# A change to a kernel

A Trainium2 kernel in raw Bass. Each change is traced through the code before it is run; then its result is given, and at the end why.

## The inputs

The reference program's inputs, by name, type and shape:

~~~text
x: float32 [12500, 32]
src: int32 [400000]
dst: int32 [400000]
edge_attr_16: float32 [400000, 16]
edge_attr_2: float32 [400000, 2]
L0_gnn_attn_w: float32 [64]
L1_gnn_Wf1: float32 [80, 64]
L1_gnn_bf1: float32 [64]
L1_gnn_Wf2: float32 [64, 64]
L1_gnn_bf2: float32 [64]
L1_gnn_Wn1: float32 [64, 64]
L1_gnn_bn1: float32 [64]
L1_gnn_Wn2: float32 [64, 32]
L1_gnn_bn2: float32 [32]
L2_gnn_weight: float32 [25, 32, 32]
L2_gnn_root_weight: float32 [32, 32]
L2_gnn_bias: float32 [32]
L3_gnn_W: float32 [64, 32]
L3_gnn_b: float32 [32]
~~~

## The kernel

This version passes the check below. Parts that the changes do not touch are left out, as marked.

~~~python
from contextlib import ExitStack
import numpy as np
import concourse.bass as bass
from concourse import mybir
F32 = mybir.dt.float32
I32 = mybir.dt.int32
I16 = mybir.dt.int16
ALU = mybir.AluOpType
ACT = mybir.ActivationFunctionType
AX = mybir.AxisListType.X
P = 128
N = 12500
E = 400000
D = 32
NB = -(-N // P)
NP = NB * P
TPC = 4
CE = P * TPC
RING = 4
CH = -(-E // (CE * RING)) * RING
EP = CH * CE
IT = CH // RING
EA = 16
FH = 64
HW = FH + 1
# ... lines 26 to 37 left out
def build(nc, t):
    with ExitStack() as top:
# ... lines 40 to 55 left out
        pe_went_on, dve_went_on, sp_went_on = (sem(top, n) for n in ("pe_went_on", "dve_went_on", "sp_went_on"))
        def went_on(eng, signal):
            eng.sem_inc(signal, 1)
        ranges_dram = nc.dram_tensor("ranges_dram", (CH, 4), I32, kind="Internal").ap()
        x_gathered = nc.dram_tensor("x_gathered", (CH, P, TPC * D), F32, kind="Internal").ap()
        flow_rows = nc.dram_tensor("flow_rows", (NP, 2 * FH), F32, kind="Internal").ap()
        flow_sums = [nc.dram_tensor(f"flow_sums{j}", (TR, HW), F32, kind="Internal").ap() for j in range(TPC)]
        spline_sums = [nc.dram_tensor(f"spline_sums{j}", (TR, D), F32, kind="Internal").ap() for j in range(TPC)]
        x3_rows = nc.dram_tensor("x3_rows", (NP, D), F32, kind="Internal").ap()
        src_chunks = t["src"].rearrange("(c p j) -> c p j", p=P, j=TPC)
# ... lines 66 to 70 left out
        acc = sbuf(top, "acc", [P, NB, HW])
# ... lines 72 to 75 left out
        ident = sbuf(top, "ident", [P, P])
# ... lines 77 to 85 left out
        def load_range(eng, c, r):
# ... lines 87 to 96 stand in the diff
                    eng.reg_add(visits_seen[eng.engine], visits_seen[eng.engine], 1)
                    visit(b, eng.snap(visits_seen[eng.engine]))
# ... lines 99 to 104 left out
        def one_hot(out, c, b):
            return nc.vector.tensor_tensor(
                out, iota[:, bass.ds(b * P, P)].unsqueeze(1).to_broadcast([P, TPC, P]),
                cols(dst_col, c, TPC).unsqueeze(2).to_broadcast([P, TPC, P]), ALU.is_equal)
# ... lines 109 to 127 stand in the diff
        with ExitStack() as ctx:
            dst_int = sbuf(ctx, "dst_int", [P, CH, TPC], I32)
# ... lines 130 to 195 left out
        with ExitStack() as layer0:
# ... lines 197 to 200 left out
            with ExitStack() as ctx:
# ... lines 202 to 211 left out
                idx_in, rows_in, src_in, kept = (sems(ctx, n) for n in ("a_idx_in", "a_rows_in", "a_src_in", "a_kept"))
                ready, used, weighed, logit = (sem(ctx, n) for n in ("a_ready", "a_used", "a_weighed", "a_logit"))
                spread, masked_ok, max_ok, folded = (sem(ctx, n) for n in ("a_spread", "a_masked", "a_max", "a_folded"))
                extra, tick = sem(ctx, "a_extra"), sem(ctx, "a_tick")
                with nc.Block() as block:
# ... lines 217 to 267 stand in the diff
                        dve.sem_inc(folded, 2)
# ... lines 269 to 275 left out
                        def take_max(r):
                            return dve.tensor_tensor_reduce(out=masked[:], in0=ps[r % 2][:], in1=mask[:, r % 2, :],
                                                            scale=1.0, scalar=-BIG, op0=ALU.add, op1=ALU.max,
                                                            accum_out=top_s[:, 0:1])
# ... lines 280 to 296 stand in the diff
                            dve.wait_ge(spread, c + 1)
                            went_on(dve, dve_went_on)
                            take_max(r).then_inc(max_ok, 1)
                            dve.wait_ge(max_ok, c + 1)
                            fold(first_block(dve, r)).then_inc(ready, 1)
                            def visit(b, k):
                                dve.wait_ge(ready, c + 2)
                                mask_out(r, b).then_inc(extra, 1)
                                dve.reg_add(visits_added, visits_added, 1)
                                dve.wait_ge(extra, dve.snap(visits_added))
                                went_on(dve, dve_went_on)
                                take_max(r).then_inc(extra, 1)
                                dve.reg_add(visits_added, visits_added, 1)
                                dve.wait_ge(extra, dve.snap(visits_added))
                                fold(b).then_inc(extra, 1)
                                dve.reg_add(visits_added, visits_added, 1)
                                dve.wait_ge(extra, dve.snap(visits_added))
                            further_blocks(dve, r, visit)
                            dve.wait_ge(ready, c + 2)
                            dve.sem_inc(folded, 1)
                            dve.sem_inc(used, 1)
# ... lines 318 to 336 left out
            with ExitStack() as ctx:
# ... lines 338 to 348 left out
                rows_in, dst_in = sems(ctx, "b_rows_in"), sems(ctx, "b_dst_in")
# ... lines 350 to 352 left out
                used, onT_ok, on_ok, got, lin_ok, logit_ok, shift_ok, exp_ok, H_ok, summed, added, x_ready, x_done, \
                    x_added = (sem(ctx, n) for n in names)
# ... lines 355 to 366 stand in the diff
                                         x_gathered[c]).then_inc(rows_in[r], 16)
# ... lines 368 to 377 stand in the diff
                        def read(r, b, start):
# ... lines 379 to 383 left out
                        def add_up(out, r):
                            for j in range(TPC):
# ... lines 386 to 392 stand in the diff
                            def visit(b, k):
# ... lines 394 to 405 stand in the diff
                            further_blocks(pe, r, visit)
                        staggered(pe, (0, read_nodes), (2, sum_first), (3, sum_further))
                    @block.vector
                    def _(dve):
                        dve.reg_mov(visits_seen[dve.engine], 0)
                        dve.reg_mov(visits_added, 0)
                        dve.sem_inc(used, RING)
                        dve.sem_inc(dst_used, RING)
# ... lines 414 to 456 stand in the diff
            mean, var = small[:, 0, :], small[:, 1, :]
            dve.tensor_reduce(mean, X[:], AX, ALU.add).then_inc(step, 1)
# ... lines 459 to 461 left out
            dve.tensor_tensor(X[:], X[:], mean.unsqueeze(2).to_broadcast([P, NB, D]), ALU.subtract).then_inc(step, 1)
# ... lines 463 to 560 left out
        with ExitStack() as ctx:
# ... lines 562 to 590 left out
            with nc.Block() as block:
                @block.sync
                def _(sp):
                    sp.wait_ge(w_zero, 1)
                    for j in range(TPC):
                        for h in range(2):
                            sp.dma_start(w_c[j * EA:(j + 1) * EA, j, h, :],
                                         t["L1_gnn_Wf1"][2 * D:, :]).then_inc(w_in, 16)
# ... lines 599 to 607 stand in the diff
                            went_on(sp, sp_went_on)
                        sp.dma_start(idx[:, r, :], src_chunks[c]).then_inc(idx_in[r], 16)
# ... lines 610 to 629 stand in the diff
                                drained)
# ... lines 631 to 645 stand in the diff
                                       ACT.Relu).then_inc(H_ok, 1)
                    act.wait_ge(ones_ok, 2)
                    staggered(act, (0, keep_attrT), (1, give_back), (0, hidden))
                @block.tensor
                def _(pe):
                    pe.reg_mov(visits_seen[pe.engine], 0)
                    pe.wait_ge(w_in, 16 * 4 * TPC)
                    def read(r, b):
                        for j in range(TPC):
                            last = pe.matmul(ps_h[r % 2][:, j * P:(j + 1) * P], onT[:, r % 2, j * P:(j + 1) * P],
# ... lines 656 to 658 left out
                    def add_up(out, r):
                        for j in range(TPC):
# ... lines 661 to 671 stand in the diff
                        pe.wait_ge(H_ok, c + 1)
                        add_up(ps_s[r % 2], r).then_inc(summed, 1)
                        for j in range(TPC):
# ... lines 675 to 681 stand in the diff
                        pe.wait_ge(onT_ok, c + 1)
                        read(r, first_block(pe, r)).then_inc(got, 1)
                        def visit(b, k):
# ... lines 685 to 694 stand in the diff
                        further_blocks(pe, r, visit)
                    staggered(pe, (0, turn_attr), (1, sum_first), (0, before_relu), (2, sum_further))
                @block.vector
                def _(dve):
                    dve.memset(w_c[:], 0.0).then_inc(w_zero, 1)
                    dve.memset(attr[:], 1.0).then_inc(ones_ok, 1)
                    dve.memset(H[:], 1.0).then_inc(ones_ok, 1)
# ... lines 702 to 713 stand in the diff
                        dve.wait_ge(same_ok, c + 1)
                        dve.tensor_tensor(earlier[:], same[:, r, :, :],
                                          below[:].unsqueeze(1).to_broadcast([P, TPC, P]),
# ... lines 717 to 726 stand in the diff
                                                 op1=ALU.mult).then_inc(moved, 1)
                        dve.wait_ge(moved, c + 1)
# ... lines 729 to 740 stand in the diff
# ... lines 741 to 829 left out
        with ExitStack() as ctx:
# ... lines 831 to 861 left out
            w_in, pseudo_in, place_ok, apart_ok, abs_ok, hat_ok, onT_ok, same_ok, got, U_ok, turned, UT_ok, V_ok, \
                VB_ok, msg_ok, dsummed, back_ok, x_ready, x_done, tick, done, knots_ok = (sem(ctx, n) for n in names)
            w_rows = t["L2_gnn_weight"].rearrange("(k1 k0) i o -> k0 i k1 o", k0=KS)
            with nc.Block() as block:
                @block.sync
                def _(sp):
# ... lines 868 to 887 stand in the diff
                def _(pool):
# ... lines 889 to 895 stand in the diff
                    staggered(pool, (0, put))
# ... lines 897 to 915 stand in the diff
                        act.copy(back[:, r, :, :], ps_d[:, 0:TPC * D].rearrange("p (j f) -> p j f", j=TPC)
                                 ).then_inc(back_ok, 1)
                    act.sem_inc(back_ok, 1)
                    staggered(act, (0, hats), (1, keep_UT), (3, give_back))
                @block.tensor
                def _(pe):
                    pe.reg_mov(visits_seen[pe.engine], 0)
                    pe.sem_inc(V_ok, 2)
                    pe.sem_inc(dsummed, RING)
                    pe.wait_ge(w_in, 16 * KS)
                    def read(r, b, start):
                        for j in range(TPC):
                            last = pe.matmul(ps_g[:, j * D:(j + 1) * D], onT[:, r % 2, j * P:(j + 1) * P],
# ... lines 929 to 935 stand in the diff
                            o = ps_v[r % 2][:, j * VW:j * VW + KS * D]
                            pe.matmul(o, U_lo[:, r % 2, j * P:(j + 1) * P], w_lo[:].rearrange("k a o -> k (a o)"),
                                      start=True, stop=False)
# ... lines 939 to 952 stand in the diff
                        def visit(b, k):
# ... lines 954 to 960 stand in the diff
                        for j in range(TPC):
                            last = pe.matmul(ps_d[:, j * D:(j + 1) * D], same[:, r, j, :], msg[:, r % 2, j, :],
                                             start=True, stop=True)
                        last.then_inc(dsummed, 1)
                    staggered(pe, (2, by_weights), (1, turn_U), (0, read_nodes), (3, sum_same))
                @block.vector
                def _(dve):
                    dve.memset(one[:], 1.0).then_inc(knots_ok, 1)
# ... lines 969 to 996 stand in the diff
                                          .rearrange("p j (k o) -> p j k o", k=KS),
                                          hat[:, r, :, 1, :].unsqueeze(3).to_broadcast([P, TPC, KS, D]),
                                          ALU.mult).then_inc(VB_ok, 1)
                        dve.wait_ge(VB_ok, c + 1)
# ... lines 1001 to 1009 stand in the diff
# ... lines 1010 to 1085 left out
        with ExitStack() as ctx:
# ... lines 1087 to 1091 left out
            idx_in, rows_in = (sems(ctx, n) for n in ("g_idx", "g_rows"))
            names = ("g_on", "g_sum", "g_added", "g_xr", "g_xd", "g_xa", "g_tick", "g_done")
            on_ok, summed, added, x_ready, x_done, x_added, tick, done = (sem(ctx, n) for n in names)
# ... lines 1095 to 1111 stand in the diff
                    def add_up(out, r):
                        for j in range(TPC):
# ... lines 1114 to 1126 stand in the diff
                        further_blocks(pe, r, visit)
                    staggered(pe, (0, sum_first), (1, sum_further))
                @block.vector
                def _(dve):
                    dve.reg_mov(visits_seen[dve.engine], 0)
# ... lines 1132 to 1145 stand in the diff
            tmp = sbuf(ctx, "tmp3", [P, NB, D])
# ... lines 1147 to 1157 left out
            with nc.Block() as block:
# ... lines 1159 to 1186 left out
                def _(dve):
# ... lines 1188 to 1195 left out
                    with dve.Fori(0, NS) as k:
                        xb = X[:, bass.ds(k * GB, GB), :]
                        dve.tensor_copy(xs[:, :, 0:D], xb)
                        dve.tensor_copy(xs[:, :, D:], tmp[:, bass.ds(k * GB, GB), :]).then_inc(xs_ok, 1)
# ... lines 1200 to 1202 left out
                        dve.tensor_tensor(xb, xb, h[:], ALU.add).then_inc(x_ok, 1)
# ... lines 1204 to 1211 stand in the diff
                                bass.IndirectOffsetOnAxis(ap=idx[:, r, j:j + 1], axis=0)).then_inc(rows_in[r], 16)
def scatter(pool, c, r, scattered, tables, uniq_idx, slot, tick, drained):
    for j in range(TPC):
        if not (isinstance(c, int) and c == 0):
            pool.wait_ge(scattered[j], c * 16)
# ... lines 1217 to 1237 stand in the diff
    import concourse.bacc as bacc
# ... lines 1239 to 1241 left out
    for name, rows, fill in (("x", NP, 0), ("src", EP, NP - 1), ("dst", EP, NP - 1), ("edge_attr_16", EP, 0),
                             ("edge_attr_2", EP, 0)):
# ... lines 1244 to 1255 left out
~~~

## The check

Each version is built for the chip and then run in the instruction-level simulator with its race detector on. The run must end, and the outputs must be finite and agree with the reference within bounds. A version can fail by a data race, a semaphore race, a deadlock, NaN or inf, wrong values, a read of memory that it has not written, or a refusal by the build. The simulator fills memory that was never written with NaN and refuses most reads of bytes that still belong to an earlier tile.

## Change 1, to the kernel above

~~~diff
--- before.py
+++ after.py
@@ -87,10 +87,12 @@
             eng.load(visit_regs[eng.engine][r], ranges[0:1, bass.ds(c * 4, 2)])
         def first_block(eng, r):
             return eng.snap(visit_regs[eng.engine][r][0], min_val=0, max_val=NB - 1)
-        def further_blocks(eng, r, visit):
+        def further_blocks(eng, r, visit, signal=None, value=None):
             first, last = visit_regs[eng.engine][r]
-            went_on(eng, dve_went_on if eng is nc.vector else pe_went_on)
             with eng.If_lt(first, last):
+                if signal is not None:
+                    eng.wait_ge(signal, value)
+                    went_on(eng, dve_went_on)
                 begin = eng.snap(first, min_val=0, max_val=NB - 2)
                 end = eng.snap(last, min_val=1, max_val=NB - 1)
                 with eng.Fori(begin + 1, end + 1) as b:
@@ -109,19 +111,19 @@
         def add_to_block(b, width, sums):
             a = acc[:, bass.ds(b, 1), 0:width].rearrange("p o f -> p (o f)")
             return nc.vector.tensor_tensor(a, a, sums, ALU.add)
-        def add_further(r, c, width, on, ps_x, x_ready, x_done, x_added):
+        def add_further(r, c, width, on, ps_x, x_ready, x_done, x_added, added):
             def visit(b, k):
                 one_hot(on[:, r, :, :], c, b).then_inc(x_ready, 1)
                 nc.vector.wait_ge(x_done, k)
                 nc.vector.reg_add(visits_added, visits_added, 1)
                 add_to_block(b, width, ps_x[:, 0:width]).then_inc(x_added, 1)
                 nc.vector.wait_ge(x_added, nc.vector.snap(visits_added))
-            further_blocks(nc.vector, r, visit)
-        def read_further(r, onT, dst_row, x_ready, x_done):
+            further_blocks(nc.vector, r, visit, added, c + 3)
+        def read_further(r, c, onT, dst_row, x_ready, x_done, got):
             def visit(b, k):
                 one_hot_T(onT[:, r % 2, :], dst_row[:, r, :], b).then_inc(x_ready, 1)
                 nc.vector.wait_ge(x_done, k)
-            further_blocks(nc.vector, r, visit)
+            further_blocks(nc.vector, r, visit, got, c + 1)
         def same_src(out, src_row, src_col):
             return nc.vector.tensor_tensor(out, src_row.rearrange("q (p j) -> q j p", j=TPC),
                                            src_col.unsqueeze(2).to_broadcast([P, TPC, P]), ALU.is_equal)
@@ -217,51 +219,40 @@
                     @block.sync
                     def _(sp):
                         sp.dma_start(w_att[:], t["L0_gnn_attn_w"].partition_broadcast(P)).then_inc(w_loaded, 16)
-                        def load(i, r, reused):
-                            c = i * RING + r
-                            if reused:
+                        def load(c, u, r):
+                            if reused(c):
                                 sp.wait_ge(used, c - RING + 1)
                                 went_on(sp, sp_went_on)
-                                sp.wait_ge(kept[r], i * 16)
+                                sp.wait_ge(kept[r], came(u - RING, 1))
                                 went_on(sp, sp_went_on)
                             sp.dma_start(idx[:, r, :], src_chunks[c]).then_inc(idx_in[r], 16)
                             sp.dma_start(dst_row[:, r, :], dst_rows[c].to_broadcast([P, CE])).then_inc(src_in[r], 16)
-                        for r in range(RING):
-                            load(0, r, False)
-                        with sp.Fori(1, IT) as i:
-                            for r in range(RING):
-                                load(i, r, True)
+                        staggered(sp, (0, load))
                         for r in range(RING):
                             sp.wait_ge(kept[r], 16 * IT)
                     @block.gpsimd
                     def _(pool):
-                        with pool.Fori(0, IT) as i:
-                            for r in range(RING):
-                                pool.wait_ge(idx_in[r], i * 16 + 16)
-                                pool.sem_inc(tick, 1)
-                                for j in range(TPC):
-                                    pool.indirect_dma_start(
-                                        rows[:, r, j, :], None, t["x"],
-                                        bass.IndirectOffsetOnAxis(ap=idx[:, r, j:j + 1], axis=0)).then_inc(rows_in[r], 16)
+                        def fetch(c, u, r):
+                            gather(pool, u, r, idx_in, lambda r, j: rows[:, r, j, :], t["x"], idx, rows_in, tick)
+                        staggered(pool, (0, fetch))
                     @block.scalar
                     def _(act):
-                        with act.Fori(0, IT) as i:
-                            for r in range(RING):
-                                act.wait_ge(rows_in[r], i * (16 * TPC) + 16 * TPC)
-                                act.dma_start(x_gathered[i * RING + r],
-                                              rows[:, r, :, :].rearrange("p j f -> p (j f)")).then_inc(kept[r], 16)
+                        def keep(c, u, r):
+                            act.wait_ge(rows_in[r], came(u, TPC))
+                            act.dma_start(x_gathered[c],
+                                          rows[:, r, :, :].rearrange("p j f -> p (j f)")).then_inc(kept[r], 16)
+                        staggered(act, (0, keep))
                     @block.tensor
                     def _(pe):
-                        with pe.Fori(0, IT) as i:
-                            for r in range(RING):
-                                c = i * RING + r
-                                pe.wait_ge(logit, c + 1)
-                                pe.wait_ge(folded, c + 1)
-                                for j in range(TPC):
-                                    last = pe.matmul(ps[r % 2][:, j * P:(j + 1) * P],
-                                                     s_col[:, r, j:j + 1].to_broadcast([P, P]), ident[:],
-                                                     start=True, stop=True)
-                                last.then_inc(spread, 1)
+                        def spread_out(c, u, r):
+                            pe.wait_ge(logit, c + 1)
+                            pe.wait_ge(folded, c + 1)
+                            for j in range(TPC):
+                                last = pe.matmul(ps[r % 2][:, j * P:(j + 1) * P],
+                                                 s_col[:, r, j:j + 1].to_broadcast([P, P]), ident[:],
+                                                 start=True, stop=True)
+                            last.then_inc(spread, 1)
+                        staggered(pe, (0, spread_out))
                     @block.vector
                     def _(dve):
                         dve.reg_mov(visits_seen[dve.engine], 0)
@@ -280,17 +271,17 @@
                         def fold(b):
                             m = s_max[:, bass.ds(b, 1)]
                             return dve.tensor_tensor(m, m, top_s[:, 0:1], ALU.max)
-                        def weigh(c, i, r):
-                            dve.wait_ge(rows_in[r], i * (16 * TPC) + 16 * TPC)
+                        def weigh(c, u, r):
+                            dve.wait_ge(rows_in[r], came(u, TPC))
                             dve.tensor_tensor(xw[:, r % 2, :, :], rows[:, r, :, :],
                                               w_att[:, 0:D].unsqueeze(1).to_broadcast([P, TPC, D]),
                                               ALU.mult).then_inc(weighed, 1)
                             load_range(dve, c, r)
-                            dve.wait_ge(src_in[r], i * 16 + 16)
+                            dve.wait_ge(src_in[r], came(u, 1))
                             mask_out(r, first_block(dve, r)).then_inc(masked_ok, 1)
                             dve.wait_ge(weighed, c + 1)
                             dve.tensor_reduce(s_col[:, r, :], xw[:, r % 2, :, :], AX, ALU.add).then_inc(logit, 1)
-                        def maxima(c, i, r):
+                        def maxima(c, u, r):
                             dve.wait_ge(logit, c + 1)
                             dve.tensor_copy(cols(s_src, c, TPC), s_col[:, r, :])
                             dve.wait_ge(masked_ok, c + 1)
@@ -355,12 +346,12 @@
                 with nc.Block() as block:
                     @block.sync
                     def _(sp):
-                        def load_dst(c, i, r):
+                        def load_dst(c, u, r):
                             sp.wait_ge(dst_used, c + 1)
                             went_on(sp, sp_went_on)
                             sp.dma_start(dst_row[:, r, :],
                                          dst_rows[c].to_broadcast([P, CE])).then_inc(dst_in[r], 16)
-                        def load_rows(c, i, r):
+                        def load_rows(c, u, r):
                             sp.wait_ge(used, c + 1)
                             went_on(sp, sp_went_on)
                             sp.dma_start(rows[:, r, :, :].rearrange("p j f -> p (j f)"),
@@ -368,10 +359,10 @@
                         staggered(sp, (0, load_dst), (2, load_rows))
                     @block.scalar
                     def _(act):
-                        with act.Fori(0, IT) as i:
-                            for r in range(RING):
-                                act.wait_ge(shift_ok, i * RING + r + 1)
-                                act.activation(H[:, r, :, D], shifted[:, r % 2, :], ACT.Exp).then_inc(exp_ok, 1)
+                        def exponentials(c, u, r):
+                            act.wait_ge(shift_ok, c + 1)
+                            act.activation(H[:, r, :, D], shifted[:, r % 2, :], ACT.Exp).then_inc(exp_ok, 1)
+                        staggered(act, (0, exponentials))
                     @block.tensor
                     def _(pe):
                         pe.reg_mov(visits_seen[pe.engine], 0)
@@ -386,7 +377,7 @@
                                 last = pe.matmul(out[:, 0:D + 1], on[:, r, j, :], H[:, r, j, :],
                                                  start=j == 0, stop=j == TPC - 1)
                             return last
-                        def read_nodes(c, i, r):
+                        def read_nodes(c, u, r):
                             load_range(pe, c, r)
                             pe.wait_ge(onT_ok, c + 1)
                             read(r, first_block(pe, r), True).then_inc(got, 1)
@@ -394,12 +385,12 @@
                                 pe.wait_ge(x_ready, k)
                                 read(r, b, False).then_inc(x_done, 1)
                             further_blocks(pe, r, visit)
-                        def sum_first(c, i, r):
+                        def sum_first(c, u, r):
                             pe.wait_ge(added, c + 1)
                             pe.wait_ge(on_ok, c + 1)
                             pe.wait_ge(H_ok, c + 1)
                             add_up(ps_s[r % 2], r).then_inc(summed, 1)
-                        def sum_further(c, i, r):
+                        def sum_further(c, u, r):
                             def visit(b, k):
                                 pe.wait_ge(x_ready, k)
                                 add_up(ps_x, r).then_inc(x_done, 1)
@@ -414,43 +405,42 @@
                         dve.sem_inc(added, 2)
                         def pair(r):
                             return ps_g[r % 2][:, 0:2 * TPC].rearrange("p (j k) -> p j k", k=2)
-                        def linear(c, i, r):
+                        def linear(c, u, r):
                             dve.wait_ge(got, c + 1)
                             dve.tensor_tensor(lin[:, r % 2, :], pair(r)[:, :, 0], cols(s_src, c, TPC),
                                               ALU.add).then_inc(lin_ok, 1)
-                        def by_node(c, i, r):
+                        def by_node(c, u, r):
                             load_range(dve, c, r)
-                            dve.wait_ge(dst_in[r], i * 16 + 16)
+                            dve.wait_ge(dst_in[r], came(u, 1))
                             one_hot_T(onT[:, r % 2, :], dst_row[:, r, :], first_block(dve, r)).then_inc(onT_ok, 1)
-                        def leaky(c, i, r):
+                        def leaky(c, u, r):
                             dve.wait_ge(lin_ok, c + 1)
                             dve.scalar_tensor_tensor(out=logits[:, r % 2, :], in0=lin[:, r % 2, :], scalar=SLOPE,
                                                      in1=lin[:, r % 2, :], op0=ALU.mult,
                                                      op1=ALU.max).then_inc(logit_ok, 1)
-                        def by_edge(c, i, r):
+                        def by_edge(c, u, r):
                             one_hot(on[:, r, :, :], c, first_block(dve, r)).then_inc(on_ok, 1)
-                        def shift(c, i, r):
+                        def shift(c, u, r):
                             dve.wait_ge(logit_ok, c + 1)
                             dve.tensor_tensor(shifted[:, r % 2, :], logits[:, r % 2, :], pair(r)[:, :, 1],
                                               ALU.subtract).then_inc(shift_ok, 1)
-                        def weigh(c, i, r):
+                        def weigh(c, u, r):
                             dve.wait_ge(exp_ok, c + 1)
-                            dve.wait_ge(rows_in[r], i * 16 + 16)
+                            dve.wait_ge(rows_in[r], came(u, 1))
                             dve.tensor_tensor(H[:, r, :, 0:D], rows[:, r, :, :],
                                               H[:, r, :, D:D + 1].to_broadcast([P, TPC, D]),
                                               ALU.mult).then_inc(H_ok, 1)
-                        def further_nodes(c, i, r):
-                            dve.wait_ge(got, c + 1)
-                            read_further(r, onT, dst_row, x_ready, x_done)
+                        def further_nodes(c, u, r):
+                            read_further(r, c, onT, dst_row, x_ready, x_done, got)
+                            dve.wait_ge(onT_ok, c + 1)
                             dve.sem_inc(dst_used, 1)
-                        def rows_done(c, i, r):
+                        def rows_done(c, u, r):
                             dve.wait_ge(H_ok, c + 1)
                             dve.sem_inc(used, 1)
-                        def add(c, i, r):
+                        def add(c, u, r):
                             dve.wait_ge(summed, c + 1)
                             add_to_block(first_block(dve, r), D + 1, ps_s[r % 2][:, 0:D + 1]).then_inc(added, 1)
-                            dve.wait_ge(added, c + 3)
-                            add_further(r, c, D + 1, on, ps_x, x_ready, x_done, x_added)
+                            add_further(r, c, D + 1, on, ps_x, x_ready, x_done, x_added, added)
                         staggered(dve, (1, linear), (0, by_node), (1, leaky), (0, by_edge), (1, shift), (2, weigh),
                                   (0, further_nodes), (2, rows_done), (3, add))
         def layernorm_dve(dve, tmp, small, step, v, root_ok, root_from):
@@ -599,9 +589,8 @@
                             sp.dma_start(w_c[TPC * EA:, j, h, :],
                                          t["L1_gnn_bf1"].unsqueeze(0)).then_inc(w_in, 16)
                     sp.wait_ge(ones_ok, 2)
-                    def load(i, r, reused):
-                        c = i * RING + r
-                        if reused:
+                    def load(c, u, r):
+                        if reused(c):
                             sp.wait_ge(done, c - RING + 1)
                             went_on(sp, sp_went_on)
                             sp.wait_ge(pre_ok, c - RING + 1)
@@ -610,20 +599,16 @@
                         sp.dma_start(dst_row[:, r, :], dst_rows[c].to_broadcast([P, CE])).then_inc(edges_in[r], 16)
                         sp.dma_start(attr[:, r, 0:TPC * EA], attr_chunks[c]).then_inc(edges_in[r], 16)
                         sp.dma_start(src_row[:, r, :], src_rows[c].to_broadcast([P, CE])).then_inc(edges_in[r], 16)
-                    for r in range(RING):
-                        load(0, r, False)
-                    with sp.Fori(1, IT) as i:
-                        for r in range(RING):
-                            load(i, r, True)
+                    staggered(sp, (0, load))
                     for j in range(TPC):
                         sp.wait_ge(scattered[j], 16 * CH)
                 @block.gpsimd
                 def _(pool):
                     pool.sem_inc(drained, RING - 1)
-                    def fetch(c, i, r):
-                        gather(pool, i, r, idx_in, lambda r, j: rows[:, r, j * 2 * FH:(j + 1) * 2 * FH], flow_rows,
+                    def fetch(c, u, r):
+                        gather(pool, u, r, idx_in, lambda r, j: rows[:, r, j * 2 * FH:(j + 1) * 2 * FH], flow_rows,
                                idx, rows_in, tick)
-                    def put(c, i, r):
+                    def put(c, u, r):
                         pool.wait_ge(back_ok, c + 1)
                         pool.wait_ge(uniq_ok, c + 1)
                         scatter(pool, c, r, scattered, flow_sums, uniq_idx, lambda r, j: back[:, r, j, :], tick,
@@ -631,15 +616,15 @@
                     staggered(pool, (0, fetch), (LAG, put))
                 @block.scalar
                 def _(act):
-                    def keep_attrT(c, i, r):
+                    def keep_attrT(c, u, r):
                         act.wait_ge(turned, c + 1)
                         act.copy(attrT[:, r % 2, :], ps_t[0:TPC * EA + 1, 0:P]).then_inc(attrT_ok, 1)
-                    def give_back(c, i, r):
+                    def give_back(c, u, r):
                         act.wait_ge(dsummed, c + 1)
                         act.wait_ge(drained, c + 1)
                         act.copy(back[:, r, :, :], ps_d[r % 2][:, 0:TPC * HW].rearrange("p (j f) -> p j f", j=TPC)
                                  ).then_inc(back_ok, 1)
-                    def hidden(c, i, r):
+                    def hidden(c, u, r):
                         act.wait_ge(pre_ok, c + 1)
                         act.activation(H[:, r, :, :, 0:FH],
                                        ps_h[r % 2][:].rearrange("p (j h f) -> p j h f", j=TPC, h=2),
@@ -661,11 +646,11 @@
                             last = pe.matmul(out[:, 0:HW], on[:, r, j, :], H[:, r, j, 0, :],
                                              start=j == 0, stop=j == TPC - 1)
                         return last
-                    def turn_attr(c, i, r):
+                    def turn_attr(c, u, r):
                         load_range(pe, c, r)
-                        pe.wait_ge(edges_in[r], i * 48 + 48)
+                        pe.wait_ge(edges_in[r], came(u, 3))
                         pe.transpose(ps_t[0:TPC * EA + 1, 0:P], attr[:, r, :], ident[:]).then_inc(turned, 1)
-                    def sum_first(c, i, r):
+                    def sum_first(c, u, r):
                         pe.wait_ge(added, c + 1)
                         pe.wait_ge(on_ok, c + 1)
                         pe.wait_ge(same_ok, c + 1)
@@ -675,7 +660,7 @@
                             last = pe.matmul(ps_d[r % 2][:, j * HW:(j + 1) * HW], same[:, r, j, :],
                                              H[:, r, j, 1, :], start=True, stop=True)
                         last.then_inc(dsummed, 1)
-                    def before_relu(c, i, r):
+                    def before_relu(c, u, r):
                         pe.wait_ge(attrT_ok, c + 1)
                         pe.matmul(ps_h[r % 2][:], attrT[:, r % 2, :], w_c[:].rearrange("k j h f -> k (j h f)"),
                                   start=True, stop=True, skip_group_check=True)
@@ -685,10 +670,10 @@
                             pe.wait_ge(x_ready, k)
                             read(r, b).then_inc(x_done, 1)
                         further_blocks(pe, r, visit)
-                        pe.wait_ge(rows_in[r], i * (16 * TPC) + 16 * TPC)
+                        pe.wait_ge(rows_in[r], came(u, TPC))
                         pe.matmul(ps_h[r % 2][:], ident[:], rows[:, r, :],
                                   start=False, stop=True, skip_group_check=True).then_inc(pre_ok, 1)
-                    def sum_further(c, i, r):
+                    def sum_further(c, u, r):
                         def visit(b, k):
                             pe.wait_ge(x_ready, k)
                             add_up(ps_x, r).then_inc(x_done, 1)
@@ -702,12 +687,12 @@
                     dve.reg_mov(visits_seen[dve.engine], 0)
                     dve.reg_mov(visits_added, 0)
                     dve.sem_inc(added, 2)
-                    def one_hots(c, i, r):
+                    def one_hots(c, u, r):
                         load_range(dve, c, r)
-                        dve.wait_ge(edges_in[r], i * 48 + 48)
+                        dve.wait_ge(edges_in[r], came(u, 3))
                         one_hot_T(onT[:, r % 2, :], dst_row[:, r, :], first_block(dve, r)).then_inc(onT_ok, 1)
                         one_hot(on[:, r, :, :], c, first_block(dve, r)).then_inc(on_ok, 1)
-                        dve.wait_ge(idx_in[r], i * 16 + 16)
+                        dve.wait_ge(idx_in[r], came(u, 1))
                         same_src(same[:, r, :, :], src_row[:, r, :], idx[:, r, :]).then_inc(same_ok, 1)
                         dve.tensor_tensor(away[:, r, :], dump_id[:].to_broadcast([P, TPC]), idx[:, r, :],
                                           ALU.subtract).then_inc(away_ok, 1)
@@ -717,10 +702,9 @@
                                           ALU.mult).then_inc(before, 1)
                         dve.wait_ge(before, c + 1)
                         dve.tensor_reduce(repeats[:, r, :], earlier[:], AX, ALU.add).then_inc(counted, 1)
-                    def further_nodes(c, i, r):
-                        dve.wait_ge(got, c + 1)
-                        read_further(r, onT, dst_row, x_ready, x_done)
-                    def unique(c, i, r):
+                    def further_nodes(c, u, r):
+                        read_further(r, c, onT, dst_row, x_ready, x_done, got)
+                    def unique(c, u, r):
                         dve.wait_ge(away_ok, c + 1)
                         dve.wait_ge(counted, c + 1)
                         dve.scalar_tensor_tensor(out=away[:, r, :], in0=repeats[:, r, :], scalar=1.0, in1=away[:, r, :], op0=ALU.min,
@@ -729,12 +713,11 @@
                         dve.wait_ge(drained, c + 1)
                         dve.tensor_tensor(uniq_idx[:, r, :], away[:, r, :], idx[:, r, :], ALU.add).then_inc(uniq_ok, 1)
                         dve.tensor_tensor(cols(uniq, c, TPC), away[:, r, :], idx[:, r, :], ALU.add).then_inc(done, 1)
-                    def add(c, i, r):
+                    def add(c, u, r):
                         dve.wait_ge(summed, c + 1)
+                        dve.wait_ge(dsummed, c + 1)
                         add_to_block(first_block(dve, r), HW, ps_s[r % 2][:, 0:HW]).then_inc(added, 1)
-                        dve.wait_ge(dsummed, c + 1)
-                        dve.wait_ge(added, c + 3)
-                        add_further(r, c, HW, on, ps_x, x_ready, x_done, x_added)
+                        add_further(r, c, HW, on, ps_x, x_ready, x_done, x_added, added)
                     staggered(dve, (0, one_hots), (0, further_nodes), (0, unique), (2, add))
         layer1.close()
         with ExitStack() as ctx:
@@ -868,20 +851,15 @@
                     for k0 in range(KS - 1):
                         sp.dma_start(w_lo[k0 * D:(k0 + 1) * D, :, :], w_rows[k0]).then_inc(w_in, 16)
                     sp.dma_start(w_hi[:], w_rows[KS - 1]).then_inc(w_in, 16)
-                    def load(i, r, reused):
-                        c = i * RING + r
-                        if reused:
+                    def load(c, u, r):
+                        if reused(c):
                             sp.wait_ge(done, c - RING + 1)
                             went_on(sp, sp_went_on)
                         sp.dma_start(idx[:, r, :], src_chunks[c]).then_inc(idx_in[r], 16)
                         sp.dma_start(pseudo[:, r, :], pseudo_chunks[c]).then_inc(edges_in[r], 16)
                         sp.dma_start(dst_row[:, r, :], dst_rows[c].to_broadcast([P, CE])).then_inc(edges_in[r], 16)
                         sp.dma_start(src_row[:, r, :], src_rows[c].to_broadcast([P, CE])).then_inc(edges_in[r], 16)
-                    for r in range(RING):
-                        load(0, r, False)
-                    with sp.Fori(1, IT) as i:
-                        for r in range(RING):
-                            load(i, r, True)
+                    staggered(sp, (0, load))
                     for j in range(TPC):
                         sp.wait_ge(scattered[j], 16 * CH)
                 @block.gpsimd
@@ -889,7 +867,7 @@
                     pool.iota(knots[:], [[1, KS]], base=0, channel_multiplier=0,
                               allow_small_or_imprecise_dtypes=True).then_inc(knots_ok, 1)
                     pool.sem_inc(drained, RING - 1)
-                    def put(c, i, r):
+                    def put(c, u, r):
                         pool.wait_ge(back_ok, c + 2)
                         scatter(pool, c, r, scattered, spline_sums, uniq_idx, lambda r, j: back[:, r, j, :], tick,
                                 drained)
@@ -897,19 +875,19 @@
                 @block.scalar
                 def _(act):
                     act.wait_ge(knots_ok, 2)
-                    def hats(c, i, r):
+                    def hats(c, u, r):
                         a = apart[:, r].rearrange("p e k -> p (e k)")
                         act.wait_ge(apart_ok, c + 1)
                         act.activation(a, a, ACT.Abs).then_inc(abs_ok, 1)
                         act.wait_ge(abs_ok, c + 1)
                         act.activation(hat[:, r].rearrange("p j d k -> p (j d k)"), a, ACT.Relu, bias=one[:],
                                        scale=-1.0).then_inc(hat_ok, 1)
-                    def keep_UT(c, i, r):
+                    def keep_UT(c, u, r):
                         act.wait_ge(V_ok, c + 1)
                         act.wait_ge(turned, c + 1)
                         act.copy(U_lo[:, r % 2, :], ps_lo[:])
                         act.copy(U_hi[:, r % 2, :], ps_hi[0:D, :]).then_inc(UT_ok, 1)
-                    def give_back(c, i, r):
+                    def give_back(c, u, r):
                         act.wait_ge(drained, c + 1)
                         act.copy(uniq_idx[:, r, :], cols(uniq, c, TPC))
                         act.wait_ge(dsummed, c + RING + 1)
@@ -929,7 +907,7 @@
                                              X[:, bass.ds(b, 1), :].rearrange("p o f -> p (o f)"),
                                              start=start and j == 0, stop=True, skip_group_check=True)
                         return last
-                    def by_weights(c, i, r):
+                    def by_weights(c, u, r):
                         pe.wait_ge(UT_ok, c + 1)
                         pe.wait_ge(msg_ok, c + 1)
                         for j in range(TPC):
@@ -939,14 +917,14 @@
                             last = pe.matmul(o, U_hi[:, r % 2, j * P:(j + 1) * P],
                                              w_hi[:].rearrange("k a o -> k (a o)"), start=False, stop=True)
                         last.then_inc(V_ok, 1)
-                    def turn_U(c, i, r):
+                    def turn_U(c, u, r):
                         pe.wait_ge(U_ok, c + 1)
                         for j in range(TPC):
                             u = U[:, r % 2, j, :, :].rearrange("p k f -> p (k f)")
                             pe.transpose(ps_lo[:, j * P:(j + 1) * P], u[:, 0:P], ident[:])
                             last = pe.transpose(ps_hi[0:D, j * P:(j + 1) * P], u[:, P:], ident[:])
                         last.then_inc(turned, 1)
-                    def read_nodes(c, i, r):
+                    def read_nodes(c, u, r):
                         load_range(pe, c, r)
                         pe.wait_ge(onT_ok, c + 1)
                         read(r, first_block(pe, r), True).then_inc(got, 1)
@@ -954,7 +932,7 @@
                             pe.wait_ge(x_ready, k)
                             read(r, b, False).then_inc(x_done, 1)
                         further_blocks(pe, r, visit)
-                    def sum_same(c, i, r):
+                    def sum_same(c, u, r):
                         pe.wait_ge(msg_ok, c + 3)
                         pe.wait_ge(same_ok, c + 1)
                         pe.wait_ge(back_ok, c + 1)
@@ -969,28 +947,28 @@
                     dve.wait_ge(knots_ok, 2)
                     dve.reg_mov(visits_seen[dve.engine], 0)
                     dve.sem_inc(msg_ok, 2)
-                    def prepare(c, i, r):
+                    def prepare(c, u, r):
                         load_range(dve, c, r)
-                        dve.wait_ge(edges_in[r], i * 48 + 48)
+                        dve.wait_ge(edges_in[r], came(u, 3))
                         dve.tensor_scalar(place[:, r], pseudo[:, r], float(KS - 1), 0.0, ALU.mult,
                                           ALU.max).then_inc(place_ok, 1)
                         one_hot_T(onT[:, r % 2, :], dst_row[:, r, :], first_block(dve, r)).then_inc(onT_ok, 1)
                         dve.wait_ge(place_ok, c * 2 + 1)
                         dve.tensor_scalar(place[:, r], place[:, r], float(KS - 1), None, ALU.min).then_inc(place_ok, 1)
-                        dve.wait_ge(idx_in[r], i * 16 + 16)
+                        dve.wait_ge(idx_in[r], came(u, 1))
                         dve.wait_ge(dsummed, c + 1)
                         same_src(same[:, r, :, :], src_row[:, r, :], idx[:, r, :]).then_inc(same_ok, 1)
                         dve.wait_ge(place_ok, c * 2 + 2)
                         dve.tensor_tensor(apart[:, r], place[:, r].unsqueeze(2).to_broadcast([P, TPC * 2, KS]),
                                           knots[:].unsqueeze(1).to_broadcast([P, TPC * 2, KS]),
                                           ALU.subtract).then_inc(apart_ok, 1)
-                    def spread(c, i, r):
+                    def spread(c, u, r):
                         dve.wait_ge(hat_ok, c + 1)
                         dve.wait_ge(got, c + 1)
                         dve.tensor_tensor(U[:, r % 2], hat[:, r, :, 0, :].unsqueeze(3).to_broadcast([P, TPC, KS, D]),
                                           ps_g[:, 0:TPC * D].rearrange("p (j f) -> p j f", j=TPC).unsqueeze(2)
                                           .to_broadcast([P, TPC, KS, D]), ALU.mult).then_inc(U_ok, 1)
-                    def message(c, i, r):
+                    def message(c, u, r):
                         dve.wait_ge(V_ok, c + 3)
                         dve.wait_ge(msg_ok, c + 2)
                         dve.tensor_tensor(V[:], ps_v[r % 2][:].rearrange("p (j v) -> p j v", j=TPC)[:, :, 0:KS * D]
@@ -1001,9 +979,8 @@
                         dve.wait_ge(dsummed, c + RING - 1)
                         dve.tensor_reduce(msg[:, r % 2], V[:].rearrange("p j k o -> p j o k"), AX,
                                           ALU.add).then_inc(msg_ok, 1)
-                    def further_nodes(c, i, r):
-                        dve.wait_ge(got, c + 1)
-                        read_further(r, onT, dst_row, x_ready, x_done)
+                    def further_nodes(c, u, r):
+                        read_further(r, c, onT, dst_row, x_ready, x_done, got)
                         dve.wait_ge(apart_ok, c + 1)
                         dve.sem_inc(done, 1)
                     staggered(dve, (0, prepare), (1, spread), (2, message), (0, further_nodes))
@@ -1095,17 +1072,16 @@
             with nc.Block() as block:
                 @block.sync
                 def _(sp):
-                    with sp.Fori(0, IT) as i:
-                        for r in range(RING):
-                            c = i * RING + r
-                            sp.wait_ge(done, c + 1)
-                            went_on(sp, sp_went_on)
-                            sp.dma_start(idx[:, r, :], src_chunks[c]).then_inc(idx_in[r], 16)
+                    def load(c, u, r):
+                        sp.wait_ge(done, c + 1)
+                        went_on(sp, sp_went_on)
+                        sp.dma_start(idx[:, r, :], src_chunks[c]).then_inc(idx_in[r], 16)
+                    staggered(sp, (0, load))
                 @block.gpsimd
                 def _(pool):
-                    with pool.Fori(0, IT) as i:
-                        for r in range(RING):
-                            gather(pool, i, r, idx_in, lambda r, j: rows[:, r, j, :], x3_rows, idx, rows_in, tick)
+                    def fetch(c, u, r):
+                        gather(pool, u, r, idx_in, lambda r, j: rows[:, r, j, :], x3_rows, idx, rows_in, tick)
+                    staggered(pool, (0, fetch))
                 @block.tensor
                 def _(pe):
                     pe.reg_mov(visits_seen[pe.engine], 0)
@@ -1114,13 +1090,13 @@
                             last = pe.matmul(out[:, 0:D], on[:, r, j, :], rows[:, r, j, :],
                                              start=j == 0, stop=j == TPC - 1)
                         return last
-                    def sum_first(c, i, r):
+                    def sum_first(c, u, r):
                         load_range(pe, c, r)
                         pe.wait_ge(added, c + 1)
                         pe.wait_ge(on_ok, c + 1)
-                        pe.wait_ge(rows_in[r], i * (16 * TPC) + 16 * TPC)
+                        pe.wait_ge(rows_in[r], came(u, TPC))
                         add_up(ps_s[r % 2], r).then_inc(summed, 1)
-                    def sum_further(c, i, r):
+                    def sum_further(c, u, r):
                         def visit(b, k):
                             pe.wait_ge(x_ready, k)
                             add_up(ps_x, r).then_inc(x_done, 1)
@@ -1132,14 +1108,13 @@
                     dve.reg_mov(visits_added, 0)
                     dve.sem_inc(done, RING)
                     dve.sem_inc(added, 2)
-                    def by_edge(c, i, r):
+                    def by_edge(c, u, r):
                         load_range(dve, c, r)
                         one_hot(on[:, r, :, :], c, first_block(dve, r)).then_inc(on_ok, 1)
-                    def add(c, i, r):
+                    def add(c, u, r):
                         dve.wait_ge(summed, c + 1)
                         add_to_block(first_block(dve, r), D, ps_s[r % 2][:, 0:D]).then_inc(added, 1)
-                        dve.wait_ge(added, c + 3)
-                        add_further(r, c, D, on, ps_x, x_ready, x_done, x_added)
+                        add_further(r, c, D, on, ps_x, x_ready, x_done, x_added, added)
                         dve.sem_inc(done, 1)
                     staggered(dve, (0, by_edge), (1, add))
         with ExitStack() as ctx:
@@ -1204,8 +1179,8 @@
                     dve.wait_ge(x_ok, NS)
                     layernorm_dve(dve, tmp[:], small, step, 3, root_ok, root_from)
                     dve.sem_inc(normed, 1)
-def gather(pool, i, r, idx_in, slot, table, idx, rows_in, tick):
-    pool.wait_ge(idx_in[r], i * 16 + 16)
+def gather(pool, u, r, idx_in, slot, table, idx, rows_in, tick):
+    pool.wait_ge(idx_in[r], came(u, 1))
     pool.sem_inc(tick, 1)
     for j in range(TPC):
         pool.indirect_dma_start(slot(r, j), None, table,
@@ -1217,21 +1192,25 @@
         pool.sem_inc(drained if j == TPC - 1 else tick, 1)
         pool.indirect_dma_start(tables[j], bass.IndirectOffsetOnAxis(ap=uniq_idx[:, r, j:j + 1], axis=0),
                                 slot(r, j), None, compute_op=ALU.add).then_inc(scattered[j], 16)
+def came(u, n):
+    return u * (16 * n // RING) + 16 * n
+def reused(c):
+    return not isinstance(c, int) or c >= RING
 def staggered(eng, *stages):
     for t in range(RING):
         for lag, stage in stages:
             if t >= lag:
                 stage(t - lag, 0, t - lag)
-    with eng.Fori(1, IT) as i:
+    with eng.Fori(RING, CH - RING + 1, RING) as u:
         for t in range(RING):
             for lag, stage in stages:
                 q = t - lag
-                stage(i * RING + q, i if q >= 0 else i - 1, q % RING)
+                stage(u + q, u if q >= 0 else u - RING, q % RING)
     for t in range(max(lag for lag, _ in stages)):
         for lag, stage in stages:
             if lag > t:
                 c = CH + t - lag
-                stage(c, IT - 1, c % RING)
+                stage(c, c - c % RING, c % RING)
 WEIGHTS = ["L0_gnn_attn_w", "L1_gnn_Wf1", "L1_gnn_bf1", "L1_gnn_Wf2", "L1_gnn_bf2", "L1_gnn_Wn1", "L1_gnn_bn1",
            "L1_gnn_Wn2", "L1_gnn_bn2", "L2_gnn_weight", "L2_gnn_root_weight", "L2_gnn_bias", "L3_gnn_W", "L3_gnn_b"]
 def kernel(**inputs):
~~~

### Trace

1. Hunks in order.
 - `further_blocks`: the optional wait and `went_on` move inside `If_lt`; the unconditional `went_on` is gone.
 - `add_further` and `read_further`: pass `added, c + 3` and `got, c + 1`.
 - Layer 0, first pass: loops become `staggered`, with `came(u, n)`; semaphores `idx_in`, `src_in`, `rows_in`, `kept`.
 - Layer 0, second pass: `came`; `got` wait conditional; new wait on `onT_ok` before `dst_used`; `added` wait conditional.
 - Layer 1: `load`, `fetch`, `came(u, 3)`; the `got` and `added` waits of DVE become conditional; `dsummed` wait moves ahead of the add.
 - Layer 2: the same for `load` and `got`; `done` follows `apart_ok`.
 - Last edge pass: `load`, `fetch`, `added` conditional.
 - `gather`, `came`, `reused`, `staggered`: loop variable becomes the chunk base.

2. Loop arithmetic. `CE` = 512 and `CE * RING` = 2048; 400000 / 2048 rounds up to 196, so `CH` = 784 and `IT` = 196. `Fori(RING, CH - RING + 1, RING)` runs 4, 8, ..., 780, which is 195 trips, as before. The prologue gives chunks 0 to 3. For lag 3 the epilogue gives 781, 782, 783 with `c - c % RING` = 780. Every chunk occurs once.

3. `came(u, n)` = u * 4n + 16n. At u = 0, n = 1 it is 16; at u = 4 it is 32; at u = 780 it is 3136 = 16 * 196. For n = 3, u = 4 gives 96, the old 1 * 48 + 48. For n = 4, u = 4 gives 128, the old value. A lagged stage with q < 0 gets `u - RING`, the preceding ring trip. The counts agree.

4. Does `load` now reuse a slot without its waits? Prologue chunks are the integers 0 to 3, so `reused` is false; in the loop `c` is an expression, so it is true. `came(u - RING, 1)` at u = 4 is 16, the old `i * 16` at i = 1. With lag 0 the epilogue is empty. This closes.

5. Layer 0, second pass: may `dst_row` or `onT` be overwritten early when `If_lt` is not taken? `dst_used` now follows `dve.wait_ge(onT_ok, c + 1)`, so the one-hot has read `dst_row`. `onT[:, r % 2, :]` is rewritten by `by_node(c + 2)`; before that, at tick c + 1, `linear(c)` waits `got, c + 1`. With further blocks, each visit waits `x_done`. Closed by `linear`.

6. Layer 2: `prepare(c + 2)` rewrites `onT` after `spread(c)` at tick c + 1 has waited `got, c + 1`. The single `ps_g` is rewritten by `read_nodes(c)` only after `turn_U(c - 1)` waited `U_ok, c`, which follows the read in `spread(c - 1)`. `done` after `apart_ok` covers the earlier reads of the input slots on that engine. Closed.

7. Layer 1 has no stage like `linear`. The DVE order is `(0, one_hots), (0, further_nodes), (0, unique), (2, add)`. The old `further_nodes` always held `dve.wait_ge(got, c + 1)`. The new one holds it only inside `If_lt(first, last)`. Which wait then keeps `one_hots(c)` from writing `onT[:, r % 2, :]` while the PE still reads the same half for chunk c - 2?

8. Take c = 10, half 0, shared with chunk 8; suppose chunks 8 and 9 each touch one block. This is common: 400000 edges fill about 782 chunks over 98 blocks. The needed fact is `got >= 9`. DVE waits before the write at tick 10:
 - `edges_in[2]`: `load(10)` waited `done, 7` and `pre_ok, 7`, so chunk 6 is finished.
 - tick 9 `unique(9)`: `away_ok` and `counted` are DVE's own; `drained >= 10` starts at 3 and needs seven puts, chunks 0 to 6.
 - tick 9 `add(7)`: `summed >= 8` and `dsummed >= 8`, hence `sum_first(7)`.
 - `idx_in`, `same_ok`, `before` and `moved` concern loads or DVE itself.

9. Where does PE run `sum_first(7)`? Its order is `(0, turn_attr), (1, sum_first), (0, before_relu), (2, sum_further)`, so tick 8 is `turn_attr(8)`, `sum_first(7)`, `before_relu(8)`, `sum_further(6)`. The read of `onT` for chunk 8 stands in `before_relu(8)`, after `sum_first(7)`. Matmuls start and complete in program order, so `summed = 8` proves only `before_relu(7)` done. PE may still be at `pe.wait_ge(attrT_ok, c + 1)` or inside `read(r, first_block(pe, r))` for chunk 8.

10. Could the chain through `added` help? `sum_first` on PE waits for DVE, which orders PE after DVE and not the reverse. The memory write is `one_hot_T(onT[:, r % 2, :], ...)`, and the only guard in front of it in tick 10 is `edges_in`. After `add(7)`, nothing but that already loaded input holds it. The read by PE of chunk 8 and this write of chunk 10 hit the same 512 columns with no order between them, if chunks 6 and 7 touch one block too. The Trainium skill's overview says engines are independent and meet only through semaphores. The printed DVE stages are complete here, so no unseen wait intervenes.

11. First possible meeting: c = 2 in the prologue. `one_hots(2)` at tick 2 follows ticks 0 and 1, in which `add` does not run at all (lag 2). If chunks 0 and 1 each touch one block, no DVE wait concerns PE, and `onT` half 0 may be rewritten before PE reads chunk 0.

12. Last edge pass: `add(c)` no longer waits for its own `added`. Between `add(c - 2)` and `add(c - 1)` stands only `one_hot` for c; `summed >= c` implies `added >= c`, which is `add(c - 3)`. Both adds may touch one block of `acc`. The skill's Vector page says DRAIN is no fence for a read after write, but that one intervening DVE op removed the measured staleness. There is no semaphore order here, so this is a second, weaker suspicion. In Layer 1 the `same_ok` wait and in Layer 0 the `lin_ok` wait stand between two adds.

13. No new wait lacks a producer: `got` and `added` inside the branch have the same counts as before, and PE increments `got` ahead of its own branch. No cycle appears. The forecast is a race on `onT` in Layer 1 between the DVE write of chunk c and the PE read of chunk c - 2, met from chunk 2 when chunks lie in one block; the `acc` pair comes later. Wrong sums could also result, but the detector should report the unordered pair first.

Verdict before the run: it fails with a data race (chance of passing: 7 in 100).

### Result

The version failed with a data race.

~~~text
RaceCondition: Single-core race (core 0)
READ(acc) without proper synchronization with prior op WRITE(acc) which is DVE instruction #11680, but this READ is only synchronized with DVE instructions through #11679.
Prior Instruction I-2937 : DVE TensorTensor out=[dt.float32@acc_set:R[DVE_tmp_2942][[6370, 128], [1, 33]]] in=[dt.float32@acc_set:R[DVE_tmp_2942][[6370, 128], [1, 33]], dt.float32@ps_sb0_set:[[512, 128], [1, 33]]] op=AluOpType.add  update:S[b_added]++1
Current Instruction I-2990 : DVE TensorTensor out=[dt.float32@acc_set:R[DVE_tmp_2995][[6370, 128], [1, 33]]] in=[dt.float32@acc_set:R[DVE_tmp_2995][[6370, 128], [1, 33]], dt.float32@ps_sb1_set:[[512, 128], [1, 33]]] op=AluOpType.add  update:S[b_added]++1
~~~

## Trying a fix

The prior WRITE, #11680, and the current READ of `acc` are consecutive Layer 0 adds (`b_added`, `ps_sb0` and `ps_sb1`). Likely they are chunks 782 and 783: both are padding in block 97, so neither branch is taken. Step 12 cleared Layer 0 by `lin_ok`, but the last epilogue tick holds only `add(783)`. Its `summed >= 784` needs `added >= 784`, which proves `add(781)`; `H_ok` reaches `weigh(783)`, likely #11679. Moving `added, c + 3` under `If_lt` set this off. Each add must wait for its predecessor: 2 + c, ahead of the add, keeps the own-result wait conditional. Layer 1 and the last pass share the slip. So does Layer 1's conditional `got` wait, as steps 7 to 11 found; it returns after `read_further`.

~~~diff
--- before.py
+++ after.py
@@ -440,4 +440,5 @@
                         def add(c, u, r):
                             dve.wait_ge(summed, c + 1)
+                            dve.wait_ge(added, c + 2)
                             add_to_block(first_block(dve, r), D + 1, ps_s[r % 2][:, 0:D + 1]).then_inc(added, 1)
                             add_further(r, c, D + 1, on, ps_x, x_ready, x_done, x_added, added)
@@ -705,4 +706,5 @@
                     def further_nodes(c, u, r):
                         read_further(r, c, onT, dst_row, x_ready, x_done, got)
+                        dve.wait_ge(got, c + 1)
                     def unique(c, u, r):
                         dve.wait_ge(away_ok, c + 1)
@@ -717,4 +719,5 @@
                         dve.wait_ge(summed, c + 1)
                         dve.wait_ge(dsummed, c + 1)
+                        dve.wait_ge(added, c + 2)
                         add_to_block(first_block(dve, r), HW, ps_s[r % 2][:, 0:HW]).then_inc(added, 1)
                         add_further(r, c, HW, on, ps_x, x_ready, x_done, x_added, added)
@@ -1114,4 +1117,5 @@
                     def add(c, u, r):
                         dve.wait_ge(summed, c + 1)
+                        dve.wait_ge(added, c + 2)
                         add_to_block(first_block(dve, r), D, ps_s[r % 2][:, 0:D]).then_inc(added, 1)
                         add_further(r, c, D, on, ps_x, x_ready, x_done, x_added, added)
~~~

`added` starts at 2, so `c + 2` passes at chunk 0 and later proves `add(c - 1)` finished; no wait asks for its own increment. The `got` count is the old one, and PE can supply it before `unique(c)`, so no cycle arises. The remaining risk is the last add before a block ends, which now rests on the end of the block. Chance of passing: 80 in 100.

The patched version passed the check.

The pass confirms that waiting for the previous add closes the reported pair in the check; the patched version was not run on a chip. "Each add must wait" is too wide: for chunks 0 to 782 of Layer 0, other waits already ordered the adds among themselves, so only the pair 782/783 needed the new wait there. The failing run stopped in Layer 0, so no run showed by itself the pairs that the `added` waits of Layer 1 and the last pass close. "so neither branch is taken" rests on left-out ranges. The Layer 1 `got` wait, not tested alone, asks for chunk c where, after `read_further`, c - 1 would do for `onT`, giving up that overlap.

## Why change 1 failed

The deciding rule is in the message and on the Trainium skill's Vector page: queue order and DRAIN do not make a same-engine read-after-write safe. Before the change, `dve.wait_ge(added, c + 3)` after every add protected the pair. The hazard exists on a chip, but if the pair is 782/783, its stale sums would matter only in padding row 12543, so harm to the output is unclear.

The trace in hindsight. The forecast of a data race was right. It led with another pair than the reported one, `onT` in Layer 1. Step 12 suspected `acc`, but placed it in the last edge pass.

Step 12 is false: "in Layer 0 the `lin_ok` wait stand between two adds" fails for 782/783; for 781/782 no `lin_ok` wait stands there either, but the `H_ok` wait of `rows_done(783)` covers that pair. The `same_ok` claim for Layer 1 fails for 781/782 and 782/783. "stands only `one_hot` for c" fails for the last pass's 782/783, where nothing stands. Step 13's "the `acc` pair comes later" holds for the pair of the last edge pass, but an `acc` pair of Layer 0 was reported first.

The `onT` doubt of steps 7 to 11 was not reached by the failing run. By the code it is sound; the patched version closes it with an unconditional `dve.wait_ge(got, c + 1)` after `read_further`. No run showed that race by itself. That chunks lie in one block rests on left-out lines.

To carry over. When an unconditional wait moves into a branch, check every pair of dependent accesses that it ordered, on one engine or between two, with the branch not taken; another wait may already order the pair. In a staggered pipeline, include the prologue and epilogue, where the intervening stages drop out.
